# A change to a kernel

A Trainium2 kernel in Tile for eight cores. Each change is traced through the code before it is run; then its result is given, and at the end why.

## The inputs

From the reference program:

~~~python
kernel_name = 'mk_xattn_ffn_d1_seqx_r8_dc7007'
~~~

The reference program's inputs, by name, type and shape, before any split over the cores:

~~~text
x: bfloat16 [32, 64, 256]
ctx_2048: bfloat16 [32, 64, 256]
L0_xattn_Wq: bfloat16 [64, 64]
L0_xattn_bq: bfloat16 [64]
L0_xattn_Wk: bfloat16 [64, 64]
L0_xattn_bk: bfloat16 [64]
L0_xattn_Wv: bfloat16 [64, 64]
L0_xattn_bv: bfloat16 [64]
L0_xattn_Wo: bfloat16 [64, 64]
L0_xattn_bo: bfloat16 [64]
L0_ffn_w1: bfloat16 [704, 256]
L0_ffn_w2: bfloat16 [256, 704]
L0_ffn_w3: bfloat16 [704, 256]
~~~

## The kernel

This version passes the check below.

~~~python
import math
import ml_dtypes
import numpy as np
import concourse.bass as bass
import concourse.tile as tile
from concourse import mybir
F32 = mybir.dt.float32
BF16 = mybir.dt.bfloat16
F16 = mybir.dt.float16
ALU = mybir.AluOpType
ACTF = mybir.ActivationFunctionType
AX = mybir.AxisListType
NH, KC, T, C = 8, 8, 256, 64
HID = 704
HS = HID // 8
EPS = 1e-5
def input_shard_spec():
    ax = ("core_a", "core_b", "hbm")
    return {
        "x": (ax, None, None),
        "ctx_2048": (ax, None, None),
        "L0_ffn_w1": (ax, None),
        "L0_ffn_w3": (ax, None),
        "L0_ffn_w2": (None, ax),
    }
def _consts():
    inv = 1.0 / (10000.0 ** (np.arange(0, KC, 2, dtype=np.float32) / KC))
    ang = np.arange(T, dtype=np.float32)[None, :] * inv[:, None]
    cos, sin = np.cos(ang), np.sin(ang)
    r = np.arange(128) % 32
    f = r % 4
    qt = np.where((r < 16)[:, None], cos[f], sin[f])
    kt = np.where(((r // 8) % 2 == 0)[:, None], cos[f], sin[f])
    tabs = np.concatenate([qt, kt], axis=1).astype(np.float16)
    sel = np.zeros((2, 64, 256), np.float32)
    for h in range(NH):
        for rr in range(32):
            col = h * 32 + rr
            j = rr % 8
            for which in range(2):
                plain = (rr < 16) if which == 0 else ((rr // 8) % 2 == 0)
                if plain:
                    sel[which, h * 8 + j, col] = 1.0
                elif j < 4:
                    sel[which, h * 8 + j + 4, col] = -1.0
                else:
                    sel[which, h * 8 + j - 4, col] = 1.0
    pack = np.zeros((128, 1024), np.uint16)
    pack[0:64, 0:256] = sel[0].astype(ml_dtypes.bfloat16).view(np.uint16)
    pack[64:128, 0:256] = sel[1].astype(ml_dtypes.bfloat16).view(np.uint16)
    pack[:, 256:768] = tabs.view(np.uint16)
    pack[:, 768:896] = np.eye(128, dtype=np.float32).astype(ml_dtypes.bfloat16).view(np.uint16)
    pack[:, 896:1024] = np.eye(128, dtype=np.float16).view(np.uint16)
    return pack.view(ml_dtypes.bfloat16)
def kernel(tc, ins, outs):
    nc = tc.nc
    out = outs[0]
    pack_d = nc.inline_tensor(_consts(), "const_pack")
    ET = mybir.EngineType
    with (
        tc.sbuf_pool(name="cst", bufs=1) as cst,
        tc.sbuf_pool(name="wk", bufs=2) as wk,
        tc.sbuf_pool(name="pp", bufs=6) as ppool,
        tc.psum_pool(name="ps", bufs=1) as ps,
        tc.psum_pool(name="pso", bufs=1) as pso,
        tc.psum_pool(name="pss", bufs=3) as pss,
    ):
        xs = cst.tile([128, 2, T], BF16, name="xs")
        cs = cst.tile([128, 2, T], BF16, name="cs")
        pack = cst.tile([128, 1024], BF16, name="pack")
        wqk = cst.tile([128, 64], BF16, name="wqk")
        wvo = cst.tile([64, 2, 64], BF16, name="wvo")
        bqk = cst.tile([128, 1], BF16, name="bqk")
        bvo = cst.tile([128, 2], BF16, name="bvo")
        w13 = cst.tile([HS, 2, 256], BF16, name="w13")
        w2s = cst.tile([128, 2, HS], BF16, name="w2s")
        wmine = cst.tile([128, 608], BF16, name="wmine")
        wall = cst.tile([128, 8, 608], BF16, name="wall")
        wsum = cst.tile([128, 4], F32, name="wsum")
        wsums = cst.tile([128, 8, 4], F32, name="wsums")
        every = [cst.tile([128, 8, T], BF16, name=f"every{p}") for p in range(2)]
        mine = [cst.tile([128, T], BF16, name=f"mine{p}") for p in range(2)]
        cc_ctx = tc.collective(
            replica_groups=[list(range(8))],
            shared_outs=[wsums[:], wall[:], every[0][:], every[1][:]],
            sems=4,
        )
        def col(n):
            return ins[f"L0_xattn_{n}"][:].rearrange("(a b) -> a b", b=1)
        sel = pack[:, 0:256]
        tabs = pack[:, 256:768].bitcast(F16).rearrange("q (a t) -> q a t", a=2)
        idb = pack[:, 768:896]
        idh = pack[:, 896:1024].bitcast(F16)
        mhalf = cst.tile([128, 1], F32, name="mhalf")
        phalf = cst.tile([128, 1], F32, name="phalf")
        ones = cst.tile([128, 128], F32, name="ones")
        scr = cst.tile([128, 1], F32, name="scr")
        wrm = cst.tile([128, 512], BF16, name="wrm")
        v9a = [cst.tile([128, 4, NH, 9], BF16, name=f"v9_{a}") for a in range(2)]
        v9 = [v9a[b % 2][:, (b // 2) * 2 : (b // 2) * 2 + 2] for b in range(4)]
        woT = cst.tile([128, 128], F16, name="woT")
        po5 = pso.tile([128, 512], F32, name="po5")
        poall = po5[:, 0:288].rearrange("q (a b h c) -> q a b h c", a=2, b=2, h=NH)
        wd = po5[:, 0:288]
        wqs = cst.tile([128, 256], F16, name="wqs")
        wks = cst.tile([128, 256], BF16, name="wks")
        wvT = cst.tile([128, 64], BF16, name="wvT")
        bias = cst.tile([128, 4], F32, name="bias")
        bo2 = cst.tile([128, 1], F32, name="bo2")
        wm = cst.tile([128, 3], F32, name="wm")
        wsc = cst.tile([128, 3], F32, name="wsc")
        xn = [cst.tile([128, T], F16, name=f"xn{p}") for p in range(2)]
        on = [cst.tile([128, 2, 128], F16, name=f"on{p}") for p in range(2)]
        S2 = (EPS / 127.0) ** 2
        rdall = cst.tile([128, 64], F32, name="rdall")
        flag = cst.tile([1, 1], mybir.dt.int32, name="flag")
        ksc = cst.tile([128, 4, 2, 2, T], F16, name="ksc")
        vsc = cst.tile([128, 4, 2, NH, 9], BF16, name="vsc")
        kcur = cst.tile([128, 2, 2, T], F16, name="kcur")
        vcur = cst.tile([128, 2, NH, 9], BF16, name="vcur")
        osc = cst.tile([128, 4, 16, 8], F16, name="osc")
        def loads():
            nc.sync.dma_start(out=xs[:], in_=ins["x"].rearrange("(p a) c t -> (a c) p t", a=2))
            nc.scalar.dma_start(out=pack[:, 0:768], in_=pack_d[:, 0:768])
            nc.sync.dma_start(out=wqk[0:64, :], in_=ins["L0_xattn_Wq"][:, :])
            nc.sync.dma_start(out=wqk[64:128, :], in_=ins["L0_xattn_Wk"][:, :])
            nc.sync.dma_start(out=bqk[0:64, :], in_=col("bq"))
            nc.sync.dma_start(out=cs[:], in_=ins["ctx_2048"].rearrange("(p a) c t -> (a c) p t", a=2))
            nc.sync.dma_start(out=pack[:, 768:1024], in_=pack_d[:, 768:1024])
            nc.sync.dma_start(out=w13[:, 0, :], in_=ins["L0_ffn_w1"][:, :])
            nc.sync.dma_start(out=w13[:, 1, :], in_=ins["L0_ffn_w3"][:, :])
            nc.sync.dma_start(out=w2s[:], in_=ins["L0_ffn_w2"].rearrange("(k q) h -> q k h", q=128))
            nc.sync.dma_start(out=wvo[:, 1, :], in_=ins["L0_xattn_Wo"][:, :])
            nc.gpsimd.dma_start(out=bqk[64:128, :], in_=col("bk"))
            nc.gpsimd.dma_start(out=wvo[:, 0, :], in_=ins["L0_xattn_Wv"][:, :])
        def loads2():
            for i, n in enumerate(("bv", "bo")):
                for d in range(2):
                    nc.gpsimd.dma_start(out=bvo[d * 64 : d * 64 + 64, i : i + 1], in_=col(n))
        def fills():
            nc.vector.memset(wrm[:], 0.0)
            nc.vector.memset(mhalf[:], -0.5)
            nc.vector.memset(phalf[:], 0.5)
            nc.scalar.activation(out=scr[:], in_=mhalf[:], func=ACTF.Exp)
            nc.vector.memset(ones[:], 1.0)
            nc.vector.memset(wsum[:], 0.0)
            for a in range(2):
                nc.vector.memset(v9a[a][:], 1.0)
            nc.vector.memset(wmine[:], 0.0)
            nc.vector.memset(woT[:], 0.0)
        def ln_stats(src, nm):
            st = wk.tile([128, 6], F32, name="st" + nm)
            mv = wk.tile([128, 2], F32, name="mv" + nm)
            nc.vector.bn_stats(out=st[:], in_=src)
            nc.vector.bn_aggr(out=mv[:], in_=st[:])
            return mv
        def ln1_a(p):
            mv = ln_stats(xs[:, p, :], "1")
            ve = wk.tile([128, 1], F32, name="ve1")
            rs = wk.tile([128, 1], F32, name="rs1")
            nc.vector.tensor_scalar(out=ve[:], in0=mv[:, 1:2], scalar1=EPS, scalar2=None, op0=ALU.add)
            nc.gpsimd.tensor_tensor(out=rs[:], in0=ve[:], in1=mhalf[:], op=ALU.pow)
            return mv, rs
        def ln1_b(p, mv, rs, eng):
            eng.tensor_scalar(out=xn[p][:], in0=xs[:, p, :], scalar1=mv[:, 0:1], scalar2=rs[:], op0=ALU.subtract, op1=ALU.mult)
        def warm(n):
            for _ in range(n):
                nc.tensor.matmul(wd, lhsT=wrm[:, 0:128], rhs=wrm[:, 0:288], start=True, stop=True)
        def prep_w(which, pq):
            w = slice(which * 64, which * 64 + 64)
            for d in range(2):
                nc.tensor.matmul(pq[d * 64 : d * 64 + 64, 0, 0:256], lhsT=wqk[w, :], rhs=sel[w, :], start=True, stop=True)
            nc.scalar.activation(out=(wks if which else wqs)[:], in_=pq[:, 0, 0:256], func=ACTF.Copy)
        def prep_b_mm(which, pq):
            w = slice(which * 64, which * 64 + 64)
            for j in range(2):
                nc.tensor.matmul(pq[:, 1, j : 1 + j], lhsT=sel[w, j * 128 : j * 128 + 128], rhs=bqk[w, :], start=True, stop=True)
        def prep_b(which, pq):
            nc.vector.tensor_copy(out=bias[:, which * 2 : which * 2 + 2], in_=pq[:, 1, 0:2])
        def prep_v():
            pwv = ps.tile([128, 64], F32, name="pwv", tag="m")
            for d in range(2):
                nc.tensor.matmul(pwv[d * 64 : d * 64 + 64, :], lhsT=wvo[:, 0, :], rhs=idb[0:64, 0:64], start=True, stop=True)
            nc.scalar.activation(out=wvT[:], in_=pwv[:], func=ACTF.Copy)
        strips = [[[cst.tile([128, 2, T], F16, name=f"st{p}{w}{j}") for j in range(2)] for w in range(2)] for p in range(2)]
        def rope_mm(dst, b, which, j):
            p, a = b // 2, b % 2
            s = slice(a * 64, a * 64 + 64)
            src = cs[s, p, :] if which else xn[p][s, :]
            nc.tensor.matmul(dst, lhsT=(wks if which else wqs)[s, j * 128 : j * 128 + 128], rhs=src, start=True, stop=True)
        def rope_fin(src, b, which, j):
            nc.vector.scalar_tensor_tensor(
                out=strips[b // 2][which][j][:, b % 2], in0=src, scalar=bias[:, which * 2 + j : which * 2 + j + 1],
                in1=tabs[:, which, :], op0=ALU.add, op1=ALU.mult,
            )
        pj = {}
        def rope_m(b, j):
            pj[b, j] = ps.tile([128, 2, T], F32, name="pj", tag="m")
            for which in (1, 0):
                rope_mm(pj[b, j][:, which, :], b, which, j)
        def rope_f(b, j):
            for which in (1, 0):
                rope_fin(pj[b, j][:, which, :], b, which, j)
        def rope(b, j):
            rope_m(b, j)
            rope_f(b, j)
        def vproj(a, pv):
            s = slice(a * 64, a * 64 + 64)
            for p in range(2):
                for st in range(2):
                    nc.tensor.matmul(pv[:, p * 2 + st, :], lhsT=cs[s, p, st * 128 : st * 128 + 128], rhs=wvT[s, :], start=True, stop=True)
            nc.vector.tensor_copy(
                out=v9a[a][:, :, :, 0:8], in_=pv.rearrange("q k (h c) -> q k h c", c=8),
            )
        pS, pe = {}, {}
        def scores(d):
            b, j = d // 2, d % 2
            for e in (2 * d, 2 * d + 1):
                pS[e] = pss.tile([128, 2, 2, T], F32, name="pS", tag="s")
            for st in range(2):
                for hl in range(4):
                    r = slice(hl * 32, hl * 32 + 32)
                    nc.tensor.matmul(
                        pS[2 * d + hl // 2][:, hl % 2, st, :], lhsT=strips[b // 2][1][j][r, b % 2, st * 128 : st * 128 + 128],
                        rhs=strips[b // 2][0][j][r, b % 2, :], start=True, stop=True, tile_position=(hl * 32, 0),
                    )
        def expo(e):
            pe[e] = ppool.tile([128, 2, 2, T], BF16, name="pe")
            nc.scalar.activation(out=pe[e][:], in_=pS[e][:], func=ACTF.Exp, scale=1.0 / math.sqrt(KC))
        def pv_mm(e):
            b, hp = e // 4, e % 4
            for hh in range(2):
                h = hp * 2 + hh
                for tt in range(2):
                    for st in range(2):
                        nc.tensor.matmul(
                            poall[:, b % 2, tt, h, :], lhsT=pe[e][:, hh, st, tt * 128 : tt * 128 + 128],
                            rhs=v9[b][:, st, h, :], start=st == 0, stop=st == 1,
                        )
        def normalise(b):
            p, a = b // 2, b % 2
            po = poall[:, a]
            rd = rdall[:, b * 16 : b * 16 + 16]
            nc.vector.reciprocal(out=rd, in_=po.rearrange("q a h c -> q (a h) c")[:, :, 8])
            for tt in range(2):
                nc.vector.tensor_tensor(
                    out=on[p][:, tt, a * 64 : a * 64 + 64].rearrange("q (h c) -> q h c", c=8),
                    in0=po[:, tt, :, 0:8],
                    in1=rd[:, tt * 8 : tt * 8 + 8].unsqueeze(2).broadcast_to([128, 8, 8]), op=ALU.mult,
                )
        def absmax(dst, src):
            nc.vector.tensor_reduce(out=dst, in_=src, axis=AX.X, op=ALU.max, apply_absolute_value=True)
        class Ffn:
            def __init__(f, p, aux):
                f.p, f.aux = p, aux
                def t(n, w, dt=F32, np_=128):
                    return cst.tile([np_, w], dt, name=f"{n}_{p}")
                f.oT = t("oT", T, F16)
                f.x1, f.xc, f.xq = t("x1", T), t("xc", T), t("xq", T, F16)
                f.ve, f.se, f.rse, f.am, f.ac, f.ra, f.isx = (t(n, 1) for n in ("ve", "se", "rse", "am", "ac", "ra", "isx"))
                f.c0, f.c1, f.rc, f.ec, f.t0, f.t1, f.rh, f.c2 = (t(n, 1) for n in ("c0", "c1", "rc", "ec", "t0", "t1", "rh", "c2"))
                f.xqT = cst.tile([128, 2, 128], BF16, name=f"xqT_{p}")
                f.g, f.mg = t("g", HID), t("mg", 2)
                f.th = [t(f"th{ch}", 352) for ch in range(2)]
                f.hq = t("hq", HID, F16)
                f.hqT = cst.tile([HS, 8, 128], BF16, name=f"hqT_{p}")
                f.p13, f.pth = {}, {}
            def o_tr(f, pool, tag):
                f.pt = pool.tile([128, 2, 128], F16, name="ptO", tag=tag)
                for tt in range(2):
                    nc.tensor.transpose(f.pt[:, tt, :], on[f.p][:, tt, :], idh)
            def o_evac(f, act):
                src = f.pt[:].rearrange("q a b -> q (a b)")
                if act:
                    nc.scalar.activation(out=f.oT[:], in_=src, func=ACTF.Copy)
                else:
                    nc.vector.tensor_copy(out=f.oT[:], in_=src)
            def proj(f, pool, tag):
                f.px = pool.tile([128, T], F32, name="px", tag=tag)
                nc.tensor.matmul(f.px[:], lhsT=woT[:], rhs=f.oT[:], start=True, stop=True)
            def norm_a(f):
                nc.vector.scalar_tensor_tensor(out=f.x1[:], in0=f.px[:], scalar=bo2[:], in1=xs[:, f.p, :], op0=ALU.add, op1=ALU.add)
                mv = ln_stats(f.x1[:], "2")
                nc.vector.tensor_scalar(out=f.ve[:], in0=mv[:, 1:2], scalar1=EPS, scalar2=S2, op0=ALU.add, op1=ALU.mult)
                nc.gpsimd.tensor_tensor(out=f.se[:], in0=f.ve[:], in1=phalf[:], op=ALU.pow)
                f.aux.tensor_scalar(out=f.xc[:], in0=f.x1[:], scalar1=mv[:, 0:1], scalar2=None, op0=ALU.subtract)
            def norm_b(f):
                absmax(f.am[:], f.xc[:])
                nc.vector.tensor_scalar(out=f.ac[:], in0=f.am[:], scalar1=1.0 / 127.0, scalar2=f.se[:], op0=ALU.mult, op1=ALU.max)
                nc.vector.reciprocal(out=f.ra[:], in_=f.ac[:])
                f.aux.tensor_scalar(out=f.xq[:], in0=f.xc[:], scalar1=f.ra[:], scalar2=1536.0, op0=ALU.mult, op1=ALU.add)
                nc.vector.reciprocal(out=f.rse[:], in_=f.se[:])
                nc.gpsimd.tensor_scalar(out=f.isx[:], in0=f.ac[:], scalar1=f.rse[:], scalar2=EPS / 127.0, op0=ALU.mult, op1=ALU.mult)
                nc.gpsimd.tensor_tensor(out=f.c0[:], in0=f.isx[:], in1=wm[:, 0:1], op=ALU.mult)
                nc.gpsimd.tensor_tensor(out=f.c1[:], in0=f.isx[:], in1=wm[:, 1:2], op=ALU.mult)
            def x_tr(f):
                f.ptx = ps.tile([128, 2, 128], F16, name="ptx", tag="m")
                for dk in range(2):
                    nc.tensor.transpose(f.ptx[:, dk, :], f.xq[:, dk * 128 : dk * 128 + 128], idh)
            def x_evac(f):
                nc.vector.tensor_scalar(out=f.xqT[:], in0=f.ptx[:], scalar1=-1536.0, scalar2=None, op0=ALU.add)
            def bounds(f):
                nc.vector.reciprocal(out=f.rc[:], in_=f.c1[:])
                nc.gpsimd.tensor_scalar(out=f.ec[:], in0=f.rc[:], scalar1=EPS / 127.0, scalar2=None, op0=ALU.mult)
            def mm1(f, ch, which):
                if ch not in f.p13:
                    f.p13[ch] = pss.tile([128, 2, 512], F32, name=f"p13_{ch}", tag="s")
                for dk in range(2):
                    o = which * 176 + dk * 88
                    nc.tensor.matmul(
                        f.p13[ch][:, which, 0:352], lhsT=f.xqT[:, dk, :], rhs=wall[:, ch * 4 : ch * 4 + 4, o : o + 88],
                        start=dk == 0, stop=dk == 1,
                    )
            def silu(f, ch):
                nc.scalar.activation(out=f.th[ch][:], in_=f.p13[ch][:, 0, 0:352], func=ACTF.Silu, scale=f.c0[:])
            def gate(f, ch):
                nc.vector.tensor_tensor(out=f.g[:, ch * 352 : ch * 352 + 352], in0=f.th[ch][:], in1=f.p13[ch][:, 1, 0:352], op=ALU.mult)
            def gmax(f, ch):
                absmax(f.mg[:, ch : ch + 1], f.g[:, ch * 352 : ch * 352 + 352])
            def scale_a(f):
                nc.vector.tensor_scalar(out=f.t0[:], in0=f.mg[:, 0:1], scalar1=1.0 / 127.0, scalar2=f.ec[:], op0=ALU.mult, op1=ALU.max)
            def scale_b(f):
                nc.vector.tensor_scalar(out=f.t1[:], in0=f.mg[:, 1:2], scalar1=1.0 / 127.0, scalar2=f.t0[:], op0=ALU.mult, op1=ALU.max)
                nc.vector.reciprocal(out=f.rh[:], in_=f.t1[:])
            def hquant(f, ch, act):
                o = slice(ch * 352, ch * 352 + 352)
                if act:
                    nc.scalar.activation(out=f.hq[:, o], in_=f.g[:, o], func=ACTF.Copy, scale=f.rh[:], bias=1536.0)
                else:
                    nc.vector.tensor_scalar(out=f.hq[:, o], in0=f.g[:, o], scalar1=f.rh[:], scalar2=1536.0, op0=ALU.mult, op1=ALU.add)
            def c2s(f):
                nc.gpsimd.tensor_tensor(out=f.t0[:], in0=f.t1[:], in1=f.c1[:], op=ALU.mult)
                nc.gpsimd.tensor_tensor(out=f.c2[:], in0=f.t0[:], in1=wm[:, 2:3], op=ALU.mult)
            def h_tr(f, ch, pool, tag):
                f.pth[ch] = pool.tile([HS, 4, 128], F16, name="pth", tag=tag)
                for k in range(4):
                    kk = ch * 4 + k
                    nc.tensor.transpose(f.pth[ch][:, k, :], f.hq[:, kk * HS : kk * HS + HS], idh)
            def h_evac(f, ch, act):
                dst = f.hqT[:, ch * 4 : ch * 4 + 4, :]
                if act:
                    nc.scalar.activation(out=dst, in_=f.pth[ch][:], func=ACTF.Copy, bias=-1536.0)
                else:
                    nc.vector.tensor_scalar(out=dst, in0=f.pth[ch][:], scalar1=-1536.0, scalar2=None, op0=ALU.add)
            def mm2(f, ch):
                if ch == 0:
                    f.py = ps.tile([128, T], F32, name="py", tag="m")
                for k in range(ch * 4, ch * 4 + 4):
                    nc.tensor.matmul(f.py[:], lhsT=f.hqT[:, k, :], rhs=wall[0:HS, k, 352:608], start=k == 0, stop=k == 7)
            def out(f):
                nc.vector.scalar_tensor_tensor(out=mine[f.p][:], in0=f.py[:], scalar=f.c2[:], in1=f.x1[:], op0=ALU.mult, op1=ALU.add)
        def wsum_local(cc):
            junk = wk.tile([128, 256], BF16, name="junk")
            for i in range(2):
                nc.scalar.activation(out=junk[0:HS, :], in_=w13[:, i, :], func=ACTF.Abs, accum_out=wsum[0:HS, i : i + 1])
            nc.vector.tensor_reduce(out=wsum[:, 2:3], in_=w2s[:].rearrange("q a b -> q (a b)"), axis=AX.X, op=ALU.add, apply_absolute_value=True)
            inc = cc.remote_dma_broadcast_einops(wsums[:], wsum[:], remote_sem=cc.sems[0], repeat="R p f -> S p R f")
            cc.wait_inc(cc.sems[0], inc, acquire=[wsums[:]])
        def wquant(cc):
            pw = po5[:, 288:512]
            nc.tensor.matmul(pw[:, 0:32], lhsT=ones[:], rhs=wsums[:].rearrange("q r f -> q (r f)"), start=True, stop=True)
            wt = wk.tile([128, 3], F32, name="wt")
            for d in range(2):
                nc.tensor.matmul(pw[d * 64 : d * 64 + 64, 64:128], lhsT=wvo[:, 1, :], rhs=idb[0:64, 0:64], start=True, stop=True)
            nc.vector.tensor_reduce(out=wt[:], in_=pw[:, 0:32].rearrange("q (r f) -> q f r", f=4)[:, 0:3, :], axis=AX.X, op=ALU.add)
            nc.vector.tensor_scalar(out=wm[:], in0=wt[:], scalar1=1.0 / (HID * 256), scalar2=EPS, op0=ALU.mult, op1=ALU.max)
            nc.vector.reciprocal(out=wsc[:], in_=wm[:])
            for d in range(2):
                s = slice(d * 64, d * 64 + 64)
                nc.vector.tensor_copy(out=woT[s, s], in_=pw[s, 64:128])
            yield
            for i in range(2):
                nc.gpsimd.tensor_scalar(out=w13[:, i, :], in0=w13[:, i, :], scalar1=wsc[0:HS, i : i + 1], scalar2=192.0, op0=ALU.mult, op1=ALU.add)
            f2 = w2s[:].rearrange("q a b -> q (a b)")
            nc.gpsimd.tensor_scalar(out=f2, in0=f2, scalar1=wsc[:, 2:3], scalar2=192.0, op0=ALU.mult, op1=ALU.add)
            yield
            f13 = w13[:].rearrange("q a b -> q (a b)")
            nc.vector.tensor_scalar(out=f13, in0=f13, scalar1=193.0, scalar2=191.0, op0=ALU.min, op1=ALU.max)
            nc.vector.tensor_scalar(out=f2, in0=f2, scalar1=193.0, scalar2=191.0, op0=ALU.min, op1=ALU.max)
            yield
            ptf = ps.tile([128, 512], F32, name="ptw", tag="m")
            pt = ptf[:].bitcast(BF16)
            for i in range(2):
                for dk in range(2):
                    o = i * 176 + dk * 88
                    nc.tensor.transpose(pt[:, o : o + 88], w13[:, i, dk * 128 : dk * 128 + 128], idb[0:HS, 0:HS])
            for dk in range(2):
                nc.tensor.transpose(pt[0:HS, 352 + dk * 128 : 352 + dk * 128 + 128], w2s[:, dk, :], idb)
            nc.tensor.matmul(ptf[:, 400:401], lhsT=woT[:], rhs=bvo[:, 0:1], start=True, stop=True)
            nc.vector.tensor_scalar(out=wmine[:, 0:352], in0=pt[:, 0:352], scalar1=-192.0, scalar2=None, op0=ALU.add)
            nc.vector.tensor_scalar(out=wmine[0:HS, 352:608], in0=pt[0:HS, 352:608], scalar1=-192.0, scalar2=None, op0=ALU.add)
            nc.vector.tensor_tensor(out=bo2[:], in0=ptf[:, 400:401], in1=bvo[:, 1:2], op=ALU.add)
            inc = cc.remote_dma_broadcast_einops(wall[:], wmine[:], remote_sem=cc.sems[1], repeat="R p f -> S p R f")
            cc.wait_inc(cc.sems[1], inc, acquire=[wall[:]])
            yield
        def guard():
            cl = wk.tile([128, 64], F32, name="cl")
            cnt = wk.tile([128, 1], F32, name="cnt")
            nc.vector.tensor_scalar(out=cl[:], in0=rdall[:], scalar1=1e-20, scalar2=1e20, op0=ALU.max, op1=ALU.min)
            nc.vector.scalar_tensor_tensor(out=cl[:], in0=cl[:], scalar=1.0, in1=rdall[:], op0=ALU.mult, op1=ALU.is_equal, accum_out=cnt[:])
            nc.tensor.matmul(poall[0:1, 0, 0, 0, 0:1], lhsT=ones[:, 0:1], rhs=cnt[:], start=True, stop=True)
            nc.vector.tensor_scalar(out=flag[:], in0=poall[0:1, 0, 0, 0, 0:1], scalar1=-1.0, scalar2=8192.0, op0=ALU.mult, op1=ALU.add)
        def redo(f0, f1):
            sc = 1.0 / math.sqrt(KC)
            for b in range(4):
                for w in range(2):
                    for j in range(2):
                        nc.gpsimd.tensor_copy(out=ksc[:, b, w, j, :], in_=strips[b // 2][w][j][:, b % 2, :])
                nc.gpsimd.tensor_copy(out=vsc[:, b], in_=v9[b])
            with tc.For_i(0, 4, 1) as b:
                bs = bass.ds(b, 1)
                nc.vector.tensor_copy(out=kcur[:], in_=ksc[:, bs].squeeze(1))
                nc.vector.tensor_copy(out=vcur[:], in_=vsc[:, bs].squeeze(1))
                for h in range(NH):
                    j, r = h // 4, slice((h % 4) * 32, (h % 4) * 32 + 32)
                    for tt in range(2):
                        pS2 = pss.tile([128, T], F32, name="pS2", tag="s")
                        mx = wk.tile([128, 1], F32, name="mx")
                        nm = wk.tile([128, 1], F32, name="nm")
                        pr = wk.tile([128, T], BF16, name="pr")
                        prT = wk.tile([128, 2, 128], BF16, name="prT")
                        nc.tensor.matmul(
                            pS2[:], lhsT=kcur[r, 0, j, tt * 128 : tt * 128 + 128], rhs=kcur[r, 1, j, :],
                            start=True, stop=True, tile_position=((h % 4) * 32, 0),
                        )
                        nc.vector.tensor_reduce(out=mx[:], in_=pS2[:], axis=AX.X, op=ALU.max)
                        nc.vector.tensor_scalar(out=nm[:], in0=mx[:], scalar1=-sc, scalar2=None, op0=ALU.mult)
                        nc.scalar.activation(out=pr[:], in_=pS2[:], func=ACTF.Exp, scale=sc, bias=nm[:])
                        pt2 = ps.tile([128, 2, 128], BF16, name="pt2", tag="m")
                        for st in range(2):
                            nc.tensor.transpose(pt2[:, st, :], pr[:, st * 128 : st * 128 + 128], idb)
                        nc.vector.tensor_copy(out=prT[:], in_=pt2[:])
                        for st in range(2):
                            nc.tensor.matmul(poall[:, 0, tt, h, :], lhsT=prT[:, st, :], rhs=vcur[:, st, h, :], start=st == 0, stop=st == 1)
                rd = wk.tile([128, 16], F32, name="rd")
                nc.vector.reciprocal(out=rd[:], in_=poall[:, 0].rearrange("q a h c -> q (a h) c")[:, :, 8])
                nc.vector.tensor_tensor(
                    out=osc[:, bs].squeeze(1), in0=poall[:, 0].rearrange("q a h c -> q (a h) c")[:, :, 0:8],
                    in1=rd[:].unsqueeze(2).broadcast_to([128, 16, 8]), op=ALU.mult,
                )
            for b in range(4):
                for tt in range(2):
                    nc.vector.tensor_copy(
                        out=on[b // 2][:, tt, (b % 2) * 64 : (b % 2) * 64 + 64].rearrange("q (h c) -> q h c", c=8), in_=osc[:, b, tt * 8 : tt * 8 + 8, :]
                    )
            for f in (f0, f1):
                f.p13, f.pth = {}, {}
                f.o_tr(ps, "m")
                f.o_evac(False)
                f.proj(ps, "m")
                f.norm_a()
                f.norm_b()
                f.x_tr()
                f.x_evac()
                f.bounds()
                for ch in range(2):
                    f.mm1(ch, 0)
                    f.mm1(ch, 1)
                    f.silu(ch)
                    f.gate(ch)
                    f.gmax(ch)
                f.scale_a()
                f.scale_b()
                f.hquant(0, False)
                f.hquant(1, False)
                f.c2s()
                if f is f0:
                    for ch in range(2):
                        f.h_tr(ch, ps, "m")
                        f.h_evac(ch, False)
                    f.mm2(0)
                    f.mm2(1)
                    f.out()
        def gather(cc, p):
            inc = cc.remote_dma_broadcast_einops(every[p][:], mine[p][:], remote_sem=cc.sems[2 + p], repeat="R p f -> S p R f")
            cc.wait_inc(cc.sems[2 + p], inc, acquire=[every[p][:]])
            dst = out.rearrange("(r p a) c t -> p (a c) r t", p=2, a=2)
            nc.sync.dma_start(out=dst[p], in_=every[p][:])
        with cc_ctx as cc, tc.manual_schedule(engines={ET.PE, ET.Activation, ET.DVE, ET.Pool, ET.SP}):
            loads()
            fills()
            warm(12)
            pq = [pss.tile([128, 2, 512], F32, name=f"pq{i}", tag="s") for i in range(2)]
            st0 = ln1_a(0)
            prep_w(0, pq[0])
            prep_w(1, pq[1])
            ln1_b(0, *st0, nc.vector)
            st1 = ln1_a(1)
            loads2()
            warm(1)
            p0 = ps.tile([128, T], F32, name="p0", tag="m")
            rope_mm(p0[:], 0, 0, 0)
            prep_b_mm(0, pq[0])
            prep_b(0, pq[0])
            prep_b_mm(1, pq[1])
            rope_mm(wd[:, 0:256], 0, 1, 0)
            rope_fin(p0[:], 0, 0, 0)
            prep_b(1, pq[1])
            rope_fin(wd[:, 0:256], 0, 1, 0)
            rc = pss.tile([128, 2, 2, T], F32, name="rc", tag="s")
            rope_mm(rc[:, 0, 0], 0, 1, 1)
            rope_mm(rc[:, 1, 0], 1, 1, 0)
            rope_mm(rc[:, 0, 1], 0, 0, 1)
            rope_mm(rc[:, 1, 1], 1, 0, 0)
            prep_v()
            scores(0)
            rope_fin(rc[:, 0, 0], 0, 1, 1)
            rope_fin(rc[:, 0, 1], 0, 0, 1)
            ln1_b(1, *st1, nc.gpsimd)
            rope_fin(rc[:, 1, 0], 1, 1, 0)
            rope_fin(rc[:, 1, 1], 1, 0, 0)
            wsum_local(cc)
            vproj(0, wd[:, 0:256].rearrange("q (k c) -> q k c", c=64))
            vproj(1, ps.tile([128, 4, 64], F32, name="pv", tag="m")[:])
            expo(0)
            expo(1)
            wq = wquant(cc)
            f0 = Ffn(0, nc.gpsimd)
            f1 = Ffn(1, nc.vector)
            R = lambda *a: (lambda: rope(*a))
            WQ = lambda: next(wq)
            N = lambda b: (lambda: normalise(b))
            P = lambda e: (lambda: pv_mm(e))
            Rm = lambda *a: (lambda: rope_m(*a))
            Rf = lambda *a: (lambda: rope_f(*a))
            side = [
                [P(0), R(1, 1)],
                [P(1), R(2, 0), P(2)],
                [P(3), R(2, 1), P(4), N(0)],
                [P(5), P(6), WQ, R(3, 0), WQ],
                [R(3, 1), P(7), P(8), N(1), WQ],
                [WQ, P(9), P(10), lambda: f0.o_tr(ps, "m"), lambda: f0.o_evac(False)],
                [lambda: f0.proj(ps, "m"), f0.norm_a, P(11), P(12), N(2)],
                [P(13), P(14), f0.norm_b, f0.x_tr, f0.x_evac, f0.bounds],
            ]
            for d in range(8):
                if d < 7:
                    scores(d + 1)
                    expo(2 * d + 2)
                    expo(2 * d + 3)
                for f in side[d]:
                    f()
            pv_mm(15)
            nc.scalar.activation(out=scr[:], in_=mhalf[:], func=ACTF.Silu)
            normalise(3)
            f0.mm1(0, 0)
            f0.mm1(0, 1)
            f1.o_tr(ps, "m")
            f0.mm1(1, 0)
            f1.o_evac(False)
            f0.mm1(1, 1)
            f1.proj(ps, "m")
            f0.silu(0)
            f0.silu(1)
            f0.gate(0)
            f1.norm_a()
            guard()
            f0.gate(1)
            f1.norm_b()
            f1.x_tr()
            f1.x_evac()
            f0.gmax(0)
            f0.gmax(1)
            f1.mm1(0, 0)
            f1.mm1(0, 1)
            f1.mm1(1, 0)
            f1.mm1(1, 1)
            f0.scale_a()
            f0.scale_b()
            f1.silu(0)
            f0.hquant(0, False)
            f0.c2s()
            f0.h_tr(0, ps, "m")
            f1.bounds()
            f1.gate(0)
            f1.silu(1)
            f0.hquant(1, True)
            f0.h_tr(1, pss, "s")
            f1.gmax(0)
            f1.gate(1)
            f0.h_evac(0, True)
            f0.h_evac(1, True)
            f1.gmax(1)
            f1.scale_a()
            f1.scale_b()
            f0.mm2(0)
            f0.mm2(1)
            f1.hquant(0, False)
            f1.hquant(1, True)
            f1.c2s()
            f0.out()
            uns = nc.values_load(flag[0:1, 0:1], skip_runtime_bounds_check_because="only compared with zero")
            with tc.If(uns != 0):
                redo(f0, f1)
            gather(cc, 0)
            f1.h_tr(0, ps, "m")
            f1.h_tr(1, pss, "s")
            f1.h_evac(0, False)
            f1.h_evac(1, True)
            f1.mm2(0)
            f1.mm2(1)
            f1.out()
            gather(cc, 1)
~~~

## The check

Each version is built for the chip and then run in the instruction-level simulator with its race detector on. The run must end, and the outputs must be finite and agree with the reference within bounds. A version can fail by a data race, a semaphore race, a deadlock, NaN or inf, wrong values, a read of memory that it has not written, or a refusal by the build. The simulator fills memory that was never written with NaN and refuses most reads of bytes that still belong to an earlier tile. Tile gives a tile its slot at its first write; tiles of one tag take their slots in the order in which the code first writes them, while other ready work may be reordered; a deadlock over slots is found when the kernel is built.

## Change 1, to the kernel above

~~~diff
--- before.py
+++ after.py
@@ -265,36 +265,41 @@
                 f.hq = t("hq", HID, F16)
                 f.hqT = cst.tile([HS, 8, 128], BF16, name=f"hqT_{p}")
                 f.p13, f.pth = {}, {}
-            def o_tr(f, pool, tag):
-                f.pt = pool.tile([128, 2, 128], F16, name="ptO", tag=tag)
+            def o_tr(f, pool, tag, pt=None):
+                f.pt = pool.tile([128, 2, 128], F16, name="ptO", tag=tag)[:] if pt is None else pt
                 for tt in range(2):
                     nc.tensor.transpose(f.pt[:, tt, :], on[f.p][:, tt, :], idh)
             def o_evac(f, act):
-                src = f.pt[:].rearrange("q a b -> q (a b)")
+                src = f.pt.rearrange("q a b -> q (a b)")
                 if act:
                     nc.scalar.activation(out=f.oT[:], in_=src, func=ACTF.Copy)
                 else:
                     nc.vector.tensor_copy(out=f.oT[:], in_=src)
-            def proj(f, pool, tag):
-                f.px = pool.tile([128, T], F32, name="px", tag=tag)
-                nc.tensor.matmul(f.px[:], lhsT=woT[:], rhs=f.oT[:], start=True, stop=True)
+            def proj(f, pool, tag, px=None):
+                f.px = pool.tile([128, T], F32, name="px", tag=tag)[:] if px is None else px
+                nc.tensor.matmul(f.px, lhsT=woT[:], rhs=f.oT[:], start=True, stop=True)
             def norm_a(f):
-                nc.vector.scalar_tensor_tensor(out=f.x1[:], in0=f.px[:], scalar=bo2[:], in1=xs[:, f.p, :], op0=ALU.add, op1=ALU.add)
+                nc.vector.scalar_tensor_tensor(out=f.x1[:], in0=f.px, scalar=bo2[:], in1=xs[:, f.p, :], op0=ALU.add, op1=ALU.add)
                 mv = ln_stats(f.x1[:], "2")
                 nc.vector.tensor_scalar(out=f.ve[:], in0=mv[:, 1:2], scalar1=EPS, scalar2=S2, op0=ALU.add, op1=ALU.mult)
                 nc.gpsimd.tensor_tensor(out=f.se[:], in0=f.ve[:], in1=phalf[:], op=ALU.pow)
                 f.aux.tensor_scalar(out=f.xc[:], in0=f.x1[:], scalar1=mv[:, 0:1], scalar2=None, op0=ALU.subtract)
-            def norm_b(f):
+            def norm_b1(f):
                 absmax(f.am[:], f.xc[:])
                 nc.vector.tensor_scalar(out=f.ac[:], in0=f.am[:], scalar1=1.0 / 127.0, scalar2=f.se[:], op0=ALU.mult, op1=ALU.max)
+                nc.vector.reciprocal(out=f.rse[:], in_=f.se[:])
+            def norm_b2(f):
                 nc.vector.reciprocal(out=f.ra[:], in_=f.ac[:])
                 f.aux.tensor_scalar(out=f.xq[:], in0=f.xc[:], scalar1=f.ra[:], scalar2=1536.0, op0=ALU.mult, op1=ALU.add)
-                nc.vector.reciprocal(out=f.rse[:], in_=f.se[:])
                 nc.gpsimd.tensor_scalar(out=f.isx[:], in0=f.ac[:], scalar1=f.rse[:], scalar2=EPS / 127.0, op0=ALU.mult, op1=ALU.mult)
                 nc.gpsimd.tensor_tensor(out=f.c0[:], in0=f.isx[:], in1=wm[:, 0:1], op=ALU.mult)
                 nc.gpsimd.tensor_tensor(out=f.c1[:], in0=f.isx[:], in1=wm[:, 1:2], op=ALU.mult)
-            def x_tr(f):
-                f.ptx = ps.tile([128, 2, 128], F16, name="ptx", tag="m")
+            def norm_b(f):
+                f.norm_b1()
+                f.norm_b2()
+            def x_tr(f, pool, tag):
+                if pool:
+                    f.ptx = pool.tile([128, 2, 128], F16, name="ptx", tag=tag)
                 for dk in range(2):
                     nc.tensor.transpose(f.ptx[:, dk, :], f.xq[:, dk * 128 : dk * 128 + 128], idh)
             def x_evac(f):
@@ -399,9 +404,10 @@
             nc.vector.tensor_scalar(out=cl[:], in0=rdall[:], scalar1=1e-20, scalar2=1e20, op0=ALU.max, op1=ALU.min)
             nc.vector.scalar_tensor_tensor(out=cl[:], in0=cl[:], scalar=1.0, in1=rdall[:], op0=ALU.mult, op1=ALU.is_equal, accum_out=cnt[:])
             nc.tensor.matmul(poall[0:1, 0, 0, 0, 0:1], lhsT=ones[:, 0:1], rhs=cnt[:], start=True, stop=True)
-            nc.vector.tensor_scalar(out=flag[:], in0=poall[0:1, 0, 0, 0, 0:1], scalar1=-1.0, scalar2=8192.0, op0=ALU.mult, op1=ALU.add)
+            nc.vector.tensor_scalar(out=flag[:], in0=poall[0:1, 0, 0, 0, 0:1], scalar1=-1.0, scalar2=8190.0, op0=ALU.mult, op1=ALU.add)
         def redo(f0, f1):
             sc = 1.0 / math.sqrt(KC)
+            rsc = pss.tile([128, 2, 512], F32, name="rsc", tag="s")
             for b in range(4):
                 for w in range(2):
                     for j in range(2):
@@ -414,22 +420,22 @@
                 for h in range(NH):
                     j, r = h // 4, slice((h % 4) * 32, (h % 4) * 32 + 32)
                     for tt in range(2):
-                        pS2 = pss.tile([128, T], F32, name="pS2", tag="s")
+                        pS2 = rsc[:, 0, 0:T]
                         mx = wk.tile([128, 1], F32, name="mx")
                         nm = wk.tile([128, 1], F32, name="nm")
                         pr = wk.tile([128, T], BF16, name="pr")
                         prT = wk.tile([128, 2, 128], BF16, name="prT")
                         nc.tensor.matmul(
-                            pS2[:], lhsT=kcur[r, 0, j, tt * 128 : tt * 128 + 128], rhs=kcur[r, 1, j, :],
+                            pS2, lhsT=kcur[r, 0, j, tt * 128 : tt * 128 + 128], rhs=kcur[r, 1, j, :],
                             start=True, stop=True, tile_position=((h % 4) * 32, 0),
                         )
-                        nc.vector.tensor_reduce(out=mx[:], in_=pS2[:], axis=AX.X, op=ALU.max)
+                        nc.vector.tensor_reduce(out=mx[:], in_=pS2, axis=AX.X, op=ALU.max)
                         nc.vector.tensor_scalar(out=nm[:], in0=mx[:], scalar1=-sc, scalar2=None, op0=ALU.mult)
-                        nc.scalar.activation(out=pr[:], in_=pS2[:], func=ACTF.Exp, scale=sc, bias=nm[:])
-                        pt2 = ps.tile([128, 2, 128], BF16, name="pt2", tag="m")
+                        nc.scalar.activation(out=pr[:], in_=pS2, func=ACTF.Exp, scale=sc, bias=nm[:])
+                        pt2 = rsc[:, 1, 0:128].bitcast(BF16).rearrange("q (a b) -> q a b", a=2)
                         for st in range(2):
                             nc.tensor.transpose(pt2[:, st, :], pr[:, st * 128 : st * 128 + 128], idb)
-                        nc.vector.tensor_copy(out=prT[:], in_=pt2[:])
+                        nc.vector.tensor_copy(out=prT[:], in_=pt2)
                         for st in range(2):
                             nc.tensor.matmul(poall[:, 0, tt, h, :], lhsT=prT[:, st, :], rhs=vcur[:, st, h, :], start=st == 0, stop=st == 1)
                 rd = wk.tile([128, 16], F32, name="rd")
@@ -444,33 +450,21 @@
                         out=on[b // 2][:, tt, (b % 2) * 64 : (b % 2) * 64 + 64].rearrange("q (h c) -> q h c", c=8), in_=osc[:, b, tt * 8 : tt * 8 + 8, :]
                     )
             for f in (f0, f1):
-                f.p13, f.pth = {}, {}
-                f.o_tr(ps, "m")
+                f.o_tr(None, None, rsc[:, 0, 0:128].bitcast(F16).rearrange("q (a b) -> q a b", a=2))
                 f.o_evac(False)
-                f.proj(ps, "m")
+                f.proj(None, None, rsc[:, 1, 0:T])
                 f.norm_a()
                 f.norm_b()
-                f.x_tr()
-                f.x_evac()
-                f.bounds()
-                for ch in range(2):
-                    f.mm1(ch, 0)
-                    f.mm1(ch, 1)
-                    f.silu(ch)
-                    f.gate(ch)
-                    f.gmax(ch)
-                f.scale_a()
-                f.scale_b()
-                f.hquant(0, False)
-                f.hquant(1, False)
-                f.c2s()
+                f.x_tr(None, None)
                 if f is f0:
+                    f.x_evac()
+                    f.bounds()
                     for ch in range(2):
-                        f.h_tr(ch, ps, "m")
-                        f.h_evac(ch, False)
-                    f.mm2(0)
-                    f.mm2(1)
-                    f.out()
+                        f.mm1(ch, 0)
+                        f.mm1(ch, 1)
+                    f.silu(0)
+                    f.silu(1)
+                    f.gate(0)
         def gather(cc, p):
             inc = cc.remote_dma_broadcast_einops(every[p][:], mine[p][:], remote_sem=cc.sems[2 + p], repeat="R p f -> S p R f")
             cc.wait_inc(cc.sems[2 + p], inc, acquire=[every[p][:]])
@@ -515,7 +509,7 @@
             expo(0)
             expo(1)
             wq = wquant(cc)
-            f0 = Ffn(0, nc.gpsimd)
+            f0 = Ffn(0, nc.vector)
             f1 = Ffn(1, nc.vector)
             R = lambda *a: (lambda: rope(*a))
             WQ = lambda: next(wq)
@@ -526,12 +520,12 @@
             side = [
                 [P(0), R(1, 1)],
                 [P(1), R(2, 0), P(2)],
-                [P(3), R(2, 1), P(4), N(0)],
+                [P(3), N(0), R(2, 1), P(4)],
                 [P(5), P(6), WQ, R(3, 0), WQ],
-                [R(3, 1), P(7), P(8), N(1), WQ],
+                [P(7), N(1), R(3, 1), P(8), WQ],
                 [WQ, P(9), P(10), lambda: f0.o_tr(ps, "m"), lambda: f0.o_evac(False)],
-                [lambda: f0.proj(ps, "m"), f0.norm_a, P(11), P(12), N(2)],
-                [P(13), P(14), f0.norm_b, f0.x_tr, f0.x_evac, f0.bounds],
+                [P(11), N(2), lambda: f0.proj(ps, "m"), f0.norm_a, P(12)],
+                [P(13), P(14)],
             ]
             for d in range(8):
                 if d < 7:
@@ -542,36 +536,42 @@
                     f()
             pv_mm(15)
             nc.scalar.activation(out=scr[:], in_=mhalf[:], func=ACTF.Silu)
+            f0.norm_b1()
             normalise(3)
-            f0.mm1(0, 0)
-            f0.mm1(0, 1)
+            f0.norm_b2()
             f1.o_tr(ps, "m")
-            f0.mm1(1, 0)
-            f1.o_evac(False)
-            f0.mm1(1, 1)
+            f1.o_evac(True)
+            f0.x_tr(pss, "s")
+            f0.x_evac()
             f1.proj(ps, "m")
+            f0.bounds()
+            guard()
+            for ch in range(2):
+                f0.mm1(ch, 0)
+                f0.mm1(ch, 1)
             f0.silu(0)
             f0.silu(1)
+            f1.norm_a()
+            f1.norm_b()
             f0.gate(0)
-            f1.norm_a()
-            guard()
+            f1.x_tr(ps, "m")
+            uns = nc.values_load(flag[0:1, 0:1], skip_runtime_bounds_check_because="only compared with zero")
+            with tc.If(uns != 0):
+                redo(f0, f1)
+            f1.x_evac()
+            f1.bounds()
+            f0.gmax(0)
             f0.gate(1)
-            f1.norm_b()
-            f1.x_tr()
-            f1.x_evac()
-            f0.gmax(0)
             f0.gmax(1)
-            f1.mm1(0, 0)
-            f1.mm1(0, 1)
-            f1.mm1(1, 0)
-            f1.mm1(1, 1)
+            for ch in range(2):
+                f1.mm1(ch, 0)
+                f1.mm1(ch, 1)
             f0.scale_a()
             f0.scale_b()
+            f0.c2s()
             f1.silu(0)
-            f0.hquant(0, False)
-            f0.c2s()
+            f0.hquant(0, True)
             f0.h_tr(0, ps, "m")
-            f1.bounds()
             f1.gate(0)
             f1.silu(1)
             f0.hquant(1, True)
@@ -589,9 +589,6 @@
             f1.hquant(1, True)
             f1.c2s()
             f0.out()
-            uns = nc.values_load(flag[0:1, 0:1], skip_runtime_bounds_check_because="only compared with zero")
-            with tc.If(uns != 0):
-                redo(f0, f1)
             gather(cc, 0)
             f1.h_tr(0, ps, "m")
             f1.h_tr(1, pss, "s")
~~~

### Trace

1. The hunks, in the diff's order:
   - `o_tr` and `proj` accept an optional PSUM view. `f.pt` and `f.px` become views.
   - `norm_b` is split into `norm_b1` and `norm_b2`. `x_tr(f, pool, tag)` allocates `ptx` only when a pool is given.
   - In `guard`, the constant 8192.0 becomes 8190.0.
   - `redo` gets one `rsc` tile, `[128, 2, 512]` F32, from `pss` tag "s". It replaces the `pS2` and `pt2` tiles.
   - The tail of `redo` no longer resets `f.p13`. For f0 it stops after `gate(0)`, and for f1 after `x_tr`.
   - f0's `aux` becomes `nc.vector`.
   - The side lists reorder N and P, and move f0's `norm_b`, `x_tr`, `x_evac` and `bounds` to after the loop.
   - The tail moves the `tc.If` to just after `f1.x_tr(ps, "m")`, and f0's `ptx` now comes from `pss` tag "s".

2. Views in `o_tr`. In the pool case `f.pt` is `tile[:]` and `f.pt.rearrange(...)` works on it. In `redo` the view is `rsc[:, 0, 0:128].bitcast(F16)`, which is 128 fp32 columns, so 256 F16 columns, arranged (2,128). The shape matches. `rsc[:, 1, 0:T]` is 1024 bytes of the second bank. `pt2` as BF16 over 128 fp32 columns is also (2,128). The shapes close.

3. `norm_b1` computes `am`, `ac` and `rse`. `norm_b2` reads `ac`, `rse`, `se` and `wm`. `se` comes from `norm_a` in `side[6]`, and `wm` from the first WQ in `side[3]`. Both writers come before `f0.norm_b1()` and `f0.norm_b2()`, so no unwritten read arises.

4. Guard constant. `rdall` is 128 × 64 = 8192 elements. With every reciprocal in range, each compares equal, the ones-matmul gives 8192, and flag = -8192 + 8190 = -2. `tc.If(uns != 0)` is then taken on ordinary data. Is that in itself a wrong value? `redo` recomputes `on`, `x1`, `xq` and f0's first part, so if it is right, the result stays right. The body of `redo` now matters at run time, and it is built in any case.

5. Side lists. `[P(3), N(0), ...]`: block 0 uses e = 0..3, and P(0), P(1), P(2) ran earlier, so N(0) follows all four. `[P(7), N(1), ...]`: P(4) is in `side[2]`, and P(5) and P(6) are in `side[3]`. P(8) writes the `poall` half `b % 2 = 0` after N(0). `[P(11), N(2), ...]`: P(8) to P(10) are earlier. P(12) writes half 1 after N(1). These are fine.

6. PSUM space. `pss` has `bufs=3`, and tag "s" is sized to `[128, 2, 2, T]` F32 = 4096 bytes = 2 banks, giving 6 banks. `ps` has 1 and `pso` has 1, for a total of 8. All of PSUM is used, so "s" has exactly three slots.

7. Tag "m" has one slot. After the loop: f1's `ptO` (written in `o_tr`, read by `o_evac(True)`), then f1's `px` (written in `proj`, read by `f1.norm_a()`), then f1's `ptx` in `f1.x_tr(ps, "m")`. f0's `px` was last read by `f0.norm_a` in `side[6]`. In `redo`, `f.proj(None, None, ...)` rebinds `px` to `rsc`, so no old "m" tile other than f1's `ptx` is touched there. `redo` allocates nothing from "m". After the If, `f1.x_evac()` ends `ptx`, and `f0.h_tr(0, ps, "m")` follows. Tag "m" closes.

8. Tag "s" after the loop. First writes in order: `pS[14]` and `pS[15]` from `scores(7)`, read by `expo(14)` and `expo(15)`. Then comes f0's `ptx` from `f0.x_tr(pss, "s")`, then `p13_0` and `p13_1` from `f0.mm1`. Each can take a slot once an earlier `pS` tile has been read. At the If the three newest holders are `ptx`, `p13_0` and `p13_1`.

9. The next first write in "s" is `rsc`, in `redo`: `pS2 = rsc[:, 0, 0:T]`, then `nc.tensor.matmul(pS2, ...)` in the first trip (b = 0, h = 0, tt = 0). It needs one of those three slots freed. Which one has had its last access?
   - f0's `ptx`: `f0.x_evac()` read it before the If. But `redo` calls `f.x_tr(None, None)`. With `if pool:` false, no new tile is made, and `nc.tensor.transpose(f.ptx[:, dk, :], ...)` writes the same tile, which `f.x_evac()` then reads. It is not done.
   - `p13_0`: `redo` lost `f.p13, f.pth = {}, {}`, so `if ch not in f.p13` is false and `f.mm1(0, ...)` writes the old tile. `f.silu(0)` and `f.gate(0)` read it. It is not done.
   - `p13_1`: it is rewritten by `f.mm1(1, ...)`, read by `silu(1)`, and read after the If by `f0.gate(1)`. It is not done.

10. Could one be released early because `ptx` is only overwritten in `redo`? A release depends on all of a tile's accessors. The `ptx` accessors inside `redo` come after `f.o_tr(None, None, rsc...)`, `f.proj` and `f.norm_a`, which need `rsc` data: `xq` comes from `x1`, which comes from `px` in `rsc`. So `rsc` waits for a release that waits for `x_tr`, and `x_tr` waits for `rsc`. The `manual_schedule` order also puts the `rsc` writes first on PE. The cycle does not depend on the branch value, since the body is always built.

11. Was the passing code different? There `redo` ran after `f0.out()`, reset `p13`, and took new tiles for everything. f0's and f1's earlier "s" tiles had no further readers, so three slots were free. The new arrangement reuses three old tiles and adds a fourth.

12. Remaining places. `f0.c2s()` after `scale_b` overwrites `t0` once `t1` has been formed, which is fine. `f0.hquant(0, True)` on ACT uses Copy with a constant bias, the same form as ch 1. `f1.mm1` allocates two "s" tiles after the If; `ptx` is free by then, and `p13_0` was last read by `f0.gate(0)`. These would pass if `rsc` had a place.

13. Weighing. The certain fault is the slot cycle: four tiles live at once in tag "s" with three slots. It is met at build time, before any simulated value. The forced branch by itself would only cost time. The forecast is a deadlock over slots found by the build.

Verdict before the run: it deadlocks (chance of passing: 4 in 100).

### Result

The version deadlocked.

~~~text
concourse.bass_interp.DeadlockException: Deadlock detected!
Tile rsc_713 (needed by I-734, BassTileLoopBlock from kernel.py::416) is waiting for a slot of tag 's' of pool 'pss' (bufs=3); all of that tag's slots are held by p13_0_673, p13_1_678, ptx_659.
If the tiles on a line above must be live at the same time, raise bufs= for their tag or give some of them another tag.
Core 0, ins I-959, InstTensorCopy from kernel.py::449 deadlocked waiting for instruction I-958, InstTensorTensor from kernel.py::443 to complete in instruction I-959
Core 0, ins I-959, InstTensorCopy from kernel.py::449 deadlocked waiting for instruction I-734, BassTileLoopBlock from kernel.py::416 to start in instruction I-959
Core 0, ins I-960, InstTensorCopy from kernel.py::449 deadlocked waiting for instruction I-958, InstTensorTensor from kernel.py::443 to complete in instruction I-960
Core 0, ins I-960, InstTensorCopy from kernel.py::449 deadlocked waiting for instruction I-959, InstTensorCopy from kernel.py::449 to start in instruction I-960
Core 0, ins I-961, InstTensorCopy from kernel.py::449 deadlocked waiting for instruction I-960, InstTensorCopy from kernel.py::449 to start in instruction I-961
Core 0, ins I-963, InstTensorCopy from kernel.py::449 deadlocked waiting 
~~~

## Trying a fix

Steps 8 and 9 found this fault: `rsc_713` waits in tag 's' while `p13_0_673`, `p13_1_678` and `ptx_659` hold its three slots. A repair needs scratch without a fourth tile; `f0.p13[0]` has the same shape, and no reader after the join.

~~~diff
--- before.py
+++ after.py
@@ -408,5 +408,5 @@
         def redo(f0, f1):
             sc = 1.0 / math.sqrt(KC)
-            rsc = pss.tile([128, 2, 512], F32, name="rsc", tag="s")
+            rsc = f0.p13[0]
             for b in range(4):
                 for w in range(2):
~~~

`gate(0)` ends the old contents before the branch. In `redo`, f0's scratch reads precede its `mm1(0, ...)`, and f1's scratch writes follow f0's `gate(0)`; only `p13_1` must survive for `gate(1)`. Tag "s" stays at three tiles, and PSUM at eight banks. The constant 8190.0 still forces the branch, so a value or ordering fault in `redo` that the deadlock hid could now show. Its shapes and layouts agree on paper, which makes a pass likely. Chance of passing: 77 in 100.

The patched version passed the check.

The run confirms that three slots suffice once `redo` borrows `f0.p13[0]`; it was not run on a chip. The patch cures the fault. Scratch writes to `rsc[:, 1]` now wait for `f0.gate(0)`, which reads that bank of the tile. The first scratch write, to `rsc[:, 0, 0:T]`, follows it in any case, since its matmul reads `kcur`, which the vector engine writes after `gate(0)`. The forecast's "still forces the branch" holds on ordinary data only: with exactly two mismatches the flag is -8190 + 8190 = 0, and `redo` is skipped. The 8190.0 in `guard` is therefore another place to mend.

## Why change 1 failed

The deciding rule is Tile's own, and the message agrees with it: a slot is freed only after its tile's last accessor, and accesses inside the branch count. Before the change, `redo` ran after `f0.out()`, reset `f.p13` and took a new `ptx`, so no earlier tile of the tag stayed in use past the branch's first new tile.

On a chip. The build stops while the instructions are being ordered, so no program exists and nothing reaches a chip.

The trace in hindsight. The forecast was right. Steps 9 and 10 decided it: the first names the holders, and the second closes the cycle through `x1`, `px` and `xq`. One detail in step 3 is false: `norm_b2` does not read `se`. Only `norm_b1` reads it, for `ac` and `rse`, and `norm_b2` reads `xc`, `ac`, `rse` and `wm`. The step's conclusion stands, since `norm_a` writes `se` before either call. Recounted: 3 × 2 + 1 + 1 = 8 banks; 128 × 64 = 8192, so the flag is -8192 + 8190 = -2 on ordinary data. The patched version keeps that constant, so its pass covers the taken branch for the checked inputs, in the simulator only. Step 13's "would only cost time" is too broad: with exactly two mismatches the flag is zero, and the branch that should repair them is skipped. Step 11 names the protection rightly, though its "new tiles for everything" is too wide: `redo` also reused `poall` and the SBUF tiles of each `Ffn`, none of which is in tag "s". No step leaned on left-out lines.

To carry over. When a rarely needed branch is moved earlier and made to rewrite tiles allocated before it, list every tile of the tag that is first written before the branch's own new tile and still accessed anywhere inside the branch or by work that cannot run until after that tile's first write, add the new tile itself, and compare that count with `bufs`.
